# A change to a kernel

A Trainium2 kernel in raw Bass. Each change is traced through the code before it is run; then its result is given, and at the end why.

## The inputs

From the reference program:

~~~python
kernel_name = 'mk_metaformer_d2_conv_nhwc768_r2_d189d4'
~~~

The reference program's inputs, by name, type and shape:

~~~text
x: float32 [1, 32, 32, 384]
L0_conv_qkv_w: float32 [384, 1152]
L0_conv_qkv_b: float32 [1152]
L0_conv_proj_w: float32 [384, 384]
L0_conv_proj_b: float32 [384]
L0_conv_rel_pos_h: float32 [63, 32]
L0_conv_rel_pos_w: float32 [63, 32]
L0_ffn_Wr: float32 [384, 8]
L0_ffn_br: float32 [8]
L0_ffn_Wgu: float32 [8, 384, 768]
L0_ffn_bgu: float32 [8, 768]
L0_ffn_Wd: float32 [8, 384, 384]
L0_ffn_bd: float32 [8, 384]
L1_conv_w_qkv: float32 [640, 384]
L1_conv_w_out: float32 [384, 384]
L1_ffn_Wg_s: float32 [1, 384, 768]
L1_ffn_Wu_s: float32 [1, 384, 768]
L1_ffn_Wd_s: float32 [1, 768, 384]
L1_ffn_Wg_r: float32 [8, 384, 768]
L1_ffn_Wu_r: float32 [8, 384, 768]
L1_ffn_Wd_r: float32 [8, 768, 384]
L1_ffn_W_router: float32 [384, 8]
L1_ffn_expert_bias: float32 [8]
~~~

## The kernel

This version passes the check below. Parts that the changes do not touch are left out, as marked.

~~~python
from contextlib import ExitStack
import concourse.bass as bass
from concourse import mybir
F32 = mybir.dt.float32
I32 = mybir.dt.int32
U32 = mybir.dt.uint32
ACT = mybir.ActivationFunctionType
ALU = mybir.AluOpType
AX = mybir.AxisListType
P = 128
GRID = 32
T = GRID * GRID
NT = T // P
C = 384
KC = C // P
D = 32
G = P // D
QK_SCALE = D ** -0.5
BANK = 512
HALF = T // BANK
WIN = 7
MASKED = -float(2 ** 100)
E = 8
TOP = 2
ALPHA, LIMIT = 1.702, 7.0
ROUTED_BLOCKS = (TOP * T + E * (P - 1)) // P
REL = 2 * GRID - 1
class Steps:
    def __init__(self, eng, sem):
        self.eng, self.sem, self.n, self.off = eng, sem, 0, None
    def value(self):
        return self.n if self.off is None else self.off + self.n
    def wait(self, ins):
        self.n += 1
        ins.then_inc(self.sem, 1)
        self.eng.wait_ge(self.sem, self.value())
    def enter(self, turn, per_turn):
        self.first, self.per = self.n, per_turn
        self.off = turn * per_turn
    def leave(self, turns):
        assert self.n - self.first == self.per
        self.off = None
        self.n = self.first + self.per * turns
class Moe:
    def __init__(self, layer, inner, shared):
        self.layer, self.I, self.shared = layer, inner, shared
# ... lines 47 to 53 left out
def build(nc, x, qkv_w, qk_b, v_b, proj_w, proj_b, rel_both, Wr0, br0, Wgu0, bgu0, Wd0, bd0,
          w_qkv1, w_out1, Wg_s, Wu_s, Wd_s, Wg_r, Wu_r, Wd_r, Wr1, br1, out, stop_after=4):
    ctx = ExitStack()
    base = [nc.sbuf_base + (-nc.sbuf_base) % 64]
    top = [0]
    def sb(name, shape, dt=F32):
        size = 2 if dt == mybir.dt.bfloat16 else 4
        for n in shape[1:]:
            size *= n
        t = nc.alloc_sbuf_tensor_at(name, shape, dt, offset=base[0])
        base[0] += size + (-size) % 64
        top[0] = max(top[0], base[0])
        return t
# ... lines 67 to 69 left out
    with ctx:
        def sem(name):
            return ctx.enter_context(nc.semaphore(name))
        X = sb("X", [P, NT, C])
        Xn = sb("Xn", [P, NT, C])
        expS = nc.alloc_sbuf_tensor_at("expS", [P, 4, 2 * BANK], F32, offset=base[0] - 4 * NT * C)
        base[0] += 4 * (4 * 2 * BANK - NT * C)
        XnT = sb("XnT", [P, KC, T])
        ident = sb("ident", [P, P])
        before = sb("before", [P, P])
# ... lines 80 to 103 left out
        place = sb("place", [P, NT, E])
# ... lines 105 to 110 left out
        ord_i = [sb(f"ord_i{n}", [P, 32], I32) for n in range(2)]
        end_i = [sb(f"end_i{n}", [P, 16], I32) for n in range(2)]
        shared_base = base[0]
        Wqkv = sb("Wqkv", [P, KC, 3 * C])
        Wproj = sb("Wproj", [P, KC, C])
        qk_bias = sb("qk_bias", [P, 2 * KC])
        v_bias = sb("v_bias", [P, C])
        p_bias = sb("p_bias", [P, C])
        relh_bd = sb("relh_bd", [P, REL, G])
        relw_bd = sb("relw_bd", [P, REL, G])
        rel_t = sb("rel_t", [P, 2, REL])
        qT = sb("qT", [P, KC, T])
        kT = sb("kT", [P, KC, T])
        relhT = sb("relhT", [P, KC, T])
        relwT = sb("relwT", [P, KC, T])
        V = sb("V", [P, NT, C])
        Qa = sb("Qa", [P, 2, G, T])
        Ka = sb("Ka", [P, 2, G, T])
        key_const = Qa[:, 1, 0, :]
        mask_const = Qa[:, 1, 1, :]
        nmax = sb("nmax", [P, KC, G * NT])
        recip = sb("recip", [P, BANK])
        attT = XnT
        base[0] = shared_base
        Wgu, Wd, bgu, bd = [], [], [], []
        for m in moes:
            base[0] = shared_base
# ... lines 138 to 145 left out
        base[0] = max(base[0], shared_base + 4 * (2 * KC * 2 * 768 + 2 * 6 * C))
# ... lines 147 to 156 left out
        PS = ctx.enter_context(nc.psum_tensor("PS", [P, 8, BANK], F32))
        xs = nc.dram_tensor("block_rows_in", [(NT + ROUTED_BLOCKS) * P, C], F32, kind="Internal").ap()
        ys = nc.dram_tensor("block_rows_out", [(NT + ROUTED_BLOCKS) * P, C], F32, kind="Internal").ap()
        key_rows = nc.dram_tensor("key_rows", [P, T], F32, kind="Internal").ap()
        mask_rows = nc.dram_tensor("mask_rows", [P, T], F32, kind="Internal").ap()
        x_in = sem("x_in")
        const_in = sem("const_in")
        pool_const = sem("pool_const")
        rel_in = sem("rel_in")
        rel_ready = sem("rel_ready")
        const_stored = sem("const_stored")
        wqkv_in = [sem("wqkv0_in"), sem("wqkv1_in")]
        dve_step = sem("dve_step")
        pool_step = sem("pool_step")
# ... lines 171 to 176 left out
        job_psum = sem("job_psum")
        job_act = sem("job_act")
        job_dve = sem("job_dve")
        aug_in = [sem("aug_in0"), sem("aug_in1")]
        aug_const_in = sem("aug_const_in")
        max_psum = sem("max_psum")
        max_done = sem("max_done")
        nmax_psum = sem("nmax_psum")
        nmax_act = sem("nmax_act")
        score_psum = sem("score_psum")
        exp_done = sem("exp_done")
        pv_done = sem("pv_done")
# ... lines 189 to 216 left out
        added = sem("added")
        out_done = sem("out_done")
        block = ctx.enter_context(nc.Block())
        per_row = 16 * G
        AUG_COUNT = [[4 * per_row, 4 * per_row, 8 * per_row], [10 * per_row, 5 * per_row, 11 * per_row]]
        JOBS = [2 * KC * HALF + NT + 16, (KC + 1) * HALF + NT]
        def jobs(layer):
            q = [("q", c, h) for c in range(KC) for h in range(HALF)]
            k = [("k", c, h) for c in range(KC if layer == 0 else 1) for h in range(HALF)]
            v = [("v", t, 0) for t in range(NT)]
            rel = [("relh", n, 0) for n in range(8)] + [("relw", n, 0) for n in range(8)]
            every = q + k + (rel if layer == 0 else []) + v
            assert len(every) == JOBS[layer]
            return every
        def by_act(kind):
            return kind in ("q", "relh")
        def units(layer):
            out = []
            for half in range(HALF):
                for kt in range(NT):
                    lo, hi = (0, NT - 1) if layer == 0 else (kt - 1, kt + 1)
                    lo, hi = max(lo, 4 * half), min(hi, 4 * half + 3)
                    if lo <= hi:
                        out.append((half, kt, (lo - 4 * half) * P, (hi + 1 - 4 * half) * P))
            return out
        U = [len(units(0)), len(units(1))]
        PV_BEFORE = [0, KC * U[0]]
        TILES = G * NT
        def keys_of(layer, qt):
            return (0, T) if layer == 0 else (max(qt - 1, 0) * P, min(qt + 2, NT) * P)
        def tiles_at(layer, u):
            return range(TILES * u // U[layer], TILES * (u + 1) // U[layer])
        for layer in range(2):
            assert tiles_at(layer, U[layer] // 2)[0] == TILES // 2
        def evacuated(eng, layer, n):
            done = jobs(0) if layer else []
            mine = done + jobs(layer)[:n + 1]
            kind = jobs(layer)[n][0]
            count = sum(by_act(j[0]) == by_act(kind) for j in mine)
            eng.wait_ge(job_act if by_act(kind) else job_dve, count)
        def flat(bank, banks):
            return PS[:, bank:bank + banks, :].rearrange("p b n -> p (b n)")
        @block.sync
        def _(sp):
# ... lines 261 to 267 left out
            for layer in range(2):
# ... lines 269 to 276 left out
                else:
                    sp.wait_ge(y_psum, moes[0].blocks)
                    sp.wait_ge(added, 8)
                    sp.dma_start(Wqkv[:, :, 0:C + 2 * P], w_qkv1.rearrange("(k p) n -> p k n", p=P)).then_inc(wqkv_in[1], 16)
                    sp.dma_start(Wproj[:, :, :], w_out1.rearrange("(k p) n -> p k n", p=P)).then_inc(wqkv_in[1], 16)
                if layer == 0:
                    sp.wait_ge(pool_const, 2)
                    sp.dma_start(key_rows[D:P, :], key_const[D:P, :]).then_inc(const_stored, 16)
                    sp.dma_start(mask_rows[D:3 * D, :], mask_const[D:3 * D, :]).then_inc(const_stored, 16)
                    sp.wait_ge(const_stored, 32)
                for s in range(2 if layer == 0 else 1):
                    for g in range(G):
                        sp.dma_start(Ka[D:P, s, g, :], key_rows[D:P, :]).then_inc(aug_const_in, 16)
                if layer == 1:
                    for s in range(2):
                        for g in range(G):
                            sp.dma_start(Qa[D:3 * D, s, g, :], mask_rows[D:3 * D, :]).then_inc(aug_const_in, 16)
                before_v = len(jobs(layer)) - NT
                evacuated(sp, layer, before_v - 1)
                evacuated(sp, layer, [n for n in range(before_v)
                                      if by_act(jobs(layer)[n][0]) != by_act(jobs(layer)[before_v - 1][0])][-1])
                for c in range(KC):
                    s = c % 2
                    if c >= 2:
                        sp.wait_ge(pv_done, PV_BEFORE[layer] + U[layer] * (c - 1))
                    for g in range(G):
                        rows = slice(D * g, D * g + D)
                        sp.dma_start(Qa[0:D, s, g, :], qT[rows, c, :]).then_inc(aug_in[s], 16)
                        if layer == 0:
                            sp.dma_start(Qa[D:2 * D, s, g, :], relhT[g:P:G, c, :]).then_inc(aug_in[s], 16)
                            sp.dma_start(Qa[2 * D:3 * D, s, g, :], relwT[g:P:G, c, :]).then_inc(aug_in[s], 16)
                            sp.dma_start(Ka[0:D, s, g, :], kT[rows, c, :]).then_inc(aug_in[s], 16)
                        elif c == 0:
                            sp.dma_start(Ka[0:D, 0, g, :], kT[rows, 0, :]).then_inc(aug_in[s], 16)
                if stop_after == 2 * layer + 1:
                    break
                m = moes[layer]
# ... lines 314 to 323 left out
                def load(b):
                    sp.dma_start(xb[:, b % 2, :], xs[bass.ds(b * P, P), :]).then_inc(xb_in[b % 2], 16)
                def load_waiting(b, par):
                    sp.wait_ge(bT_psum, m.blocks_before + b - 1)
                    sp.dma_start(xb[:, par, :], xs[bass.ds(b * P, P), :]).then_inc(xb_in[par], 16)
                def store(b, par):
                    sp.wait_ge(y_dve, m.blocks_before + b + 1)
                    sp.dma_start(ys[bass.ds(b * P, P), :], yb[:, par, :]).then_inc(y_stored[par], 16)
# ... lines 332 to 337 left out
                def step(b, par, more=True):
                    if more:
                        load_waiting(b + 2, par)
                    store(b, par)
                def steps(lo, hi):
                    for b in range(lo, hi):
                        step(b, b % 2, b + 2 < m.blocks)
# ... lines 345 to 365 left out
        def _(pool):
# ... lines 367 to 373 left out
            st.wait(pool.affine_select(out=before[:, :], in_=ones[:, :], compare_op=ALU.is_gt, fill=0.0,
                                       base=0, pattern=[[1, P]], channel_multiplier=-1))
            st.wait(pool.iota(iota_e[:, :], pattern=[[1, E]], base=0, channel_multiplier=0,
                              allow_small_or_imprecise_dtypes=True))
            st.wait(pool.iota(iota_blk[:, :], pattern=[[1, 32]], base=0, channel_multiplier=0,
                              allow_small_or_imprecise_dtypes=True))
            st.wait(pool.iota(thresholds[:, :], pattern=[[P, 8]], base=0, channel_multiplier=0,
                              allow_small_or_imprecise_dtypes=True))
            st.wait(pool.memset(thresholds[:, 0:1], -1.0))
            pool.sem_inc(pool_const, 1)
            kc = key_const.rearrange("p (h w) -> p h w", w=GRID)
            st.wait(pool.memset(key_const, 0.0))
            st.wait(pool.affine_select(out=kc[D:2 * D], in_=kc[D:2 * D], compare_op=ALU.not_equal, fill=1.0,
                                       base=-(GRID - 1), pattern=[[1, GRID], [0, GRID]], channel_multiplier=1))
            st.wait(pool.affine_select(out=kc[2 * D:3 * D], in_=kc[2 * D:3 * D], compare_op=ALU.not_equal, fill=1.0,
                                       base=-(GRID - 1), pattern=[[0, GRID], [1, GRID]], channel_multiplier=1))
            st.wait(pool.memset(key_const[3 * D:3 * D + 1, :], 1.0))
            st.wait(pool.memset(mask_const, 0.0))
            mc = mask_const.rearrange("p (h w) -> p h w", w=GRID)
            for lo, hi, start, slope in ((0, 3, 0, 0), (3, 28, 0, 1), (28, 32, 25, 0)):
                n = hi - lo
                for rows, by_row in ((slice(D, 2 * D), True), (slice(2 * D, 3 * D), False)):
# ... lines 396 to 403 left out
            pool.wait_ge(rel_in, 16 * G)
            for g in range(G):
                rows = slice(D * g, D * g + D)
                st.wait(pool.tensor_copy(relh_bd[rows, :, g], rel_t[rows, 0, :]))
                st.wait(pool.tensor_copy(relw_bd[rows, :, g], rel_t[rows, 1, :]))
            pool.sem_inc(rel_ready, 1)
            for layer in range(2):
                if stop_after <= 2 * layer + 1:
                    break
                m = moes[layer]
                pool.wait_ge(proj_psum, NT * (layer + 1))
# ... lines 415 to 422 left out
                WIN_LOAD = 16 * (3 if m.shared else 4)
# ... lines 424 to 468 left out
        def _(act):
            def ln_and_transposes(n):
                act.wait_ge(var_ready, n + 1)
                act.activation(std[:, :], var_eps[:, :], ACT.Sqrt).then_inc(std_ready, 1)
                for j in range(0, 6, 2):
                    act.wait_ge(xT_psum, 6 * n + j + 1)
                    act.activation(XnT[:, j // 2, (j % 2) * BANK:(j % 2 + 1) * BANK], PS[:, j, :],
                                   ACT.Copy).then_inc(xT_act, 1)
            for layer in range(2):
                ln_and_transposes(2 * layer)
                act.wait_ge(wqkv_in[layer], 16 * (5 if layer == 0 else 2))
                for n, (kind, a, b) in enumerate(jobs(layer)):
                    if not by_act(kind):
                        continue
                    act.wait_ge(job_psum, JOBS[0] * layer + n + 1)
                    bank = n % 8
                    if kind == "q":
                        dst = qT[:, a, b * BANK:(b + 1) * BANK]
                        if layer == 0:
                            act.activation(dst, PS[:, bank, :], ACT.Identity, bias=qk_bias[:, a:a + 1]).then_inc(job_act, 1)
                        else:
                            act.activation(dst, PS[:, bank, :], ACT.Copy).then_inc(job_act, 1)
                    else:
                        for c in range(KC):
                            last = act.activation(
                                relhT[:, c, a * P:(a + 1) * P].rearrange("p (h w) -> p h w", w=GRID),
                                PS[:, bank, 0:4 * KC * GRID].rearrange("p (h c w) -> p h c w", h=4, c=KC)[:, :, c, :],
                                ACT.Copy)
                        last.then_inc(job_act, 1)
                base = PV_BEFORE[layer]
                def chunk_exps(c, first):
                    n = c + KC * layer
                    act.wait_ge(nmax_psum, n + 1)
                    for g in range(G):
                        last = act.activation(Qa[3 * D:P, bass.ds(c % 2, 1), g, :].rearrange("p a n -> p (a n)"),
                                              PS[D * g:D * g + D, 4:6, :].rearrange("p b n -> p (b n)"), ACT.Copy)
                    last.then_inc(nmax_act, 1)
                    def unit_exps(unit, par, lo, hi, skip):
                        for pair in range(2):
                            done = c * (2 * U[layer]) + unit * 2 + (2 * base + pair + 1)
                            act.wait_ge(score_psum, done)
                            if pair == 0 and not skip:
                                act.wait_ge(pv_done, c * U[layer] + unit + (base - 1))
                            act.activation(expS[:, 2 * par + pair, :].rearrange("p (b n) -> p b n", b=2)[:, :, lo:hi],
                                           PS[:, 2 * pair:2 * pair + 2, lo:hi], ACT.Exp).then_inc(exp_done, 1)
                    if layer == 0:
                        if first:
                            unit_exps(0, 0, 0, BANK, True)
                            unit_exps(1, 1, 0, BANK, True)
                        with act.Fori(1 if first else 0, U[0] // 2) as i:
                            unit_exps(i * 2, 0, 0, BANK, False)
                            unit_exps(i * 2 + 1, 1, 0, BANK, False)
                    else:
                        for unit, (half, kt, lo, hi) in enumerate(units(1)):
                            unit_exps(unit, unit % 2, lo, hi, False)
# ... lines 524 to 534 left out
                def copy_xT(b, par):
                    act.wait_ge(bT_psum, b + (o + 1))
                    if not (isinstance(b, int) and b < 2):
                        act.wait_ge(gu_psum, b + (o - 1))
                    act.activation(xbT[:, par].rearrange("p k n -> p (k n)"), PS[:, 6, 0:C], ACT.Copy).then_inc(bT_act, 1)
# ... lines 540 to 575 left out
        def _(dve):
            st = Steps(dve, dve_step)
            def layernorm(n, eps):
# ... lines 579 to 592 left out
                for j in range(1, 6, 2):
                    dve.wait_ge(xT_psum, 6 * n + j + 1)
                    dve.tensor_copy(XnT[:, j // 2, (j % 2) * BANK:(j % 2 + 1) * BANK], PS[:, j, :]).then_inc(xT_dve, 1)
            for layer in range(2):
                layernorm(2 * layer, 1e-6)
                dve.wait_ge(wqkv_in[layer], 16 * (5 if layer == 0 else 2))
                if layer == 0:
                    st.wait(dve.tensor_tensor(X[:, :, :], X[:, :, :],
                                              p_bias[:, :].rearrange("p (a c) -> p a c", a=1).broadcast_to([P, NT, C]),
                                              ALU.add))
                for n, (kind, a, b) in enumerate(jobs(layer)):
                    if by_act(kind):
                        continue
                    dve.wait_ge(job_psum, JOBS[0] * layer + n + 1)
                    bank = n % 8
                    if kind == "k":
                        bias = qk_bias[:, KC + a:KC + a + 1] if layer == 0 else 0.0
                        dve.tensor_scalar(kT[:, a, b * BANK:(b + 1) * BANK], PS[:, bank, :], bias, QK_SCALE,
                                          ALU.add, ALU.mult).then_inc(job_dve, 1)
                    elif kind == "v":
                        if layer == 0:
                            dve.tensor_tensor(V[:, a, :], PS[:, bank, 0:C], v_bias[:, :], ALU.add).then_inc(job_dve, 1)
                        else:
                            dve.tensor_copy(V[:, a, 0:P], PS[:, bank, 0:P]).then_inc(job_dve, 1)
                    else:
                        for c in range(KC):
                            last = dve.tensor_copy(
                                relwT[:, c, :].rearrange("p (h w) -> p w h", w=GRID)[:, 4 * a:4 * a + 4, :],
                                PS[:, bank, 0:4 * KC * GRID].rearrange("p (w c h) -> p w c h", w=4, c=KC)[:, :, c, :])
                        last.then_inc(job_dve, 1)
                def maxima(c, part):
                    with dve.Fori(0, TILES // 2 // NT) as i:
                        for qt in range(NT):
                            t = i * NT + (part * TILES // 2 + qt)
                            dve.wait_ge(max_psum, t + (TILES * (KC * layer + c) + 1))
                            lo, hi = keys_of(layer, qt)
                            if c == 0:
                                pair = (i * NT + (part * TILES // 2 + qt)) % 3
                                src = PS[:, bass.ds(pair * 2, 2), :] if layer == 0 else PS[:, bass.ds(pair * 2, 1), 0:hi - lo]
                            else:
                                src = PS[:, 4:6, :] if layer == 0 else PS[:, 4 + qt % 2, 0:hi - lo]
                            dve.tensor_reduce(nmax[:, c, bass.ds(t, 1)], src, axis=AX.X if layer and c else AX.XY,
                                              op=ALU.max, negate=True).then_inc(max_done, 1)
# ... lines 636 to 724 left out
                def hidden(b, par):
                    I = m.I
# ... lines 727 to 795 left out
        def _(pe):
# ... lines 797 to 806 left out
            for layer in range(2):
# ... lines 808 to 810 left out
                for n, (kind, a, b) in enumerate(jobs(layer)):
# ... lines 812 to 823 left out
                    else:
# ... lines 825 to 827 left out
                        table = relh_bd if kind == "relh" else relw_bd
                        for r in range(4):
                            i = 4 * a + r
                            rhs = (qT[:, :, i * GRID:(i + 1) * GRID] if kind == "relh" else
                                   qT[:, :, :].rearrange("p c (h w) -> p c h w", w=GRID)[:, :, :, i])
                            last = pe.matmul(PS[:, bank, r * KC * GRID:(r + 1) * KC * GRID].rearrange("p (c n) -> p c n", c=KC),
                                             table[:, i:i + GRID, :].rearrange("p j g -> p (j g)"), rhs, start=r == 0, stop=r == 3, skip_group_check=True)
                    last.then_inc(job_psum, 1)
                njobs = len(jobs(layer))
                for n in range(njobs - 8, njobs):
                    evacuated(pe, layer, n)
                pe.wait_ge(aug_const_in, 16 * (8 if layer == 0 else 8 + 12))
                def wait_aug(c):
                    pe.wait_ge(aug_in[c % 2], AUG_COUNT[layer][c])
                def max_tile(c, t):
                    g, qt = t // NT, t % NT
                    number = TILES * (KC * layer + c) + t
                    lo, hi = keys_of(layer, qt)
                    if c == 0:
                        bank = 2 * (t % 3)
                        if t >= 3:
                            pe.wait_ge(max_done, number - 2)
                    else:
                        bank = 4 if layer == 0 else 4 + qt % 2
                        pe.wait_ge(max_done, number if layer == 0 or t == 0 else number - 1)
                    for k0 in range(lo, hi, BANK):
                        k1 = min(k0 + BANK, hi)
                        last = pe.matmul(PS[:, bank + (k0 - lo) // BANK, 0:k1 - k0], Qa[0:3 * D, c % 2, g, qt * P:(qt + 1) * P],
                                         Ka[0:3 * D, c % 2 if layer == 0 else 0, g, k0:k1], start=True, stop=True)
                    last.then_inc(max_psum, 1)
                def maxima_rows(c):
                    pe.wait_ge(max_done, TILES * (KC * layer + c + 1))
                    for qt in range(NT):
                        for g in range(G):
                            col = NT * g + qt
                            last = pe.matmul(PS[D * g:D * g + D, 4 + qt // 4, (qt % 4) * P:(qt % 4 + 1) * P],
                                             nmax[:, c, col:col + 1].broadcast_to([P, D]), ident[:, :],
                                             start=qt % 4 == 0, stop=qt % 4 == 3, skip_group_check=True)
                    last.then_inc(nmax_psum, 1)
                    pe.wait_ge(nmax_act, KC * layer + c + 1)
                def scores(c, u, pair):
                    half, kt, lo, hi = units(layer)[u]
                    use = 2 * (PV_BEFORE[layer] + U[layer] * c + u) + pair
                    if use >= 2:
                        pe.wait_ge(exp_done, use - 1)
                    for j in range(2):
                        g = 2 * pair + j
                        last = pe.matmul(PS[:, 2 * pair + j, lo:hi],
                                         Ka[:, c % 2 if layer == 0 else 0, g, kt * P:(kt + 1) * P],
                                         Qa[:, c % 2, g, half * BANK + lo:half * BANK + hi], start=True, stop=True)
                    last.then_inc(score_psum, 1)
                def weighted(c, u):
                    half, kt, lo, hi = units(layer)[u]
                    first, last_one = u % (U[layer] // 2) == 0, (u + 1) % (U[layer] // 2) == 0
                    pe.wait_ge(exp_done, 2 * (PV_BEFORE[layer] + U[layer] * c + u + 1))
                    if first and (layer or c or half):
                        pe.wait_ge(norm_done, 2 * (KC * layer + c) + half)
                    probs = [expS[:, 2 * (u % 2) + g // 2, (g % 2) * BANK + lo:(g % 2) * BANK + hi] for g in range(G)]
                    for g in range(G):
                        vcol = P * c + D * g if layer == 0 else D * g
                        pe.matmul(PS[D * g:D * g + D, 6, lo:hi], V[:, kt, vcol:vcol + D], probs[g],
                                  start=first, stop=last_one, skip_group_check=True)
                    for g in range(G):
                        last = pe.matmul(PS[D * g:D * g + D, 7, lo:hi], ones[:, 0:D], probs[g],
                                         start=first, stop=last_one, skip_group_check=True)
                    last.then_inc(pv_done, 1)
                wait_aug(0)
                for t in range(TILES):
                    max_tile(0, t)
                for c in range(KC):
                    maxima_rows(c)
                    if c + 1 < KC:
                        wait_aug(c + 1)
                    scores(c, 0, 0)
                    scores(c, 0, 1)
                    for u in range(U[layer]):
                        tiles = list(tiles_at(layer, u)) if c + 1 < KC else []
                        if u + 1 < U[layer]:
                            scores(c, u + 1, 0)
                        for t in tiles[:len(tiles) // 2]:
                            max_tile(c + 1, t)
                        if u + 1 < U[layer]:
                            scores(c, u + 1, 1)
                        for t in tiles[len(tiles) // 2:]:
                            max_tile(c + 1, t)
                        weighted(c, u)
                pe.wait_ge(norm_done, 2 * KC * (layer + 1))
                for t in range(NT):
                    if t >= 6:
# ... lines 917 to 938 left out
                WIN_LOAD = 16 * (3 if m.shared else 4)
# ... lines 940 to 997 left out
_OUT = ((1, 32, 32, 384), "float32")
def kernel(**inputs):
# ... lines 1000 to 1019 left out
    args = {k: nc.dram_tensor(f"in_{k}", v.shape, mybir.dt.from_np(v.dtype), kind="ExternalInput").ap()
            for k, v in arrays.items()}
    out = nc.dram_tensor("out_0", (T, C), mybir.dt.from_np(np.dtype(_OUT[1])), kind="ExternalOutput").ap()
# ... lines 1023 to 1026 left out
~~~

## The check

Each version is built for the chip and then run in the instruction-level simulator with its race detector on. The run must end, and the outputs must be finite and agree with the reference within bounds. A version can fail by a data race, a semaphore race, a deadlock, NaN or inf, wrong values, a read of memory that it has not written, or a refusal by the build. The simulator fills memory that was never written with NaN and refuses most reads of bytes that still belong to an earlier tile.

## Change 1, to the kernel above

~~~diff
--- before.py
+++ after.py
@@ -2,6 +2,7 @@
 import concourse.bass as bass
 from concourse import mybir
 F32 = mybir.dt.float32
+F32R = mybir.dt.float32r
 I32 = mybir.dt.int32
 U32 = mybir.dt.uint32
 ACT = mybir.ActivationFunctionType
@@ -16,6 +17,7 @@
 D = 32
 G = P // D
 QK_SCALE = D ** -0.5
+REL_SCALE = D ** 0.5
 BANK = 512
 HALF = T // BANK
 WIN = 7
@@ -73,6 +75,7 @@
         X = sb("X", [P, NT, C])
         Xn = sb("Xn", [P, NT, C])
         expS = nc.alloc_sbuf_tensor_at("expS", [P, 4, 2 * BANK], F32, offset=base[0] - 4 * NT * C)
+        xn_end = base[0]
         base[0] += 4 * (4 * 2 * BANK - NT * C)
         XnT = sb("XnT", [P, KC, T])
         ident = sb("ident", [P, P])
@@ -111,7 +114,6 @@
         ord_i = [sb(f"ord_i{n}", [P, 32], I32) for n in range(2)]
         end_i = [sb(f"end_i{n}", [P, 16], I32) for n in range(2)]
         shared_base = base[0]
-        Wqkv = sb("Wqkv", [P, KC, 3 * C])
         Wproj = sb("Wproj", [P, KC, C])
         qk_bias = sb("qk_bias", [P, 2 * KC])
         v_bias = sb("v_bias", [P, C])
@@ -119,18 +121,23 @@
         relh_bd = sb("relh_bd", [P, REL, G])
         relw_bd = sb("relw_bd", [P, REL, G])
         rel_t = sb("rel_t", [P, 2, REL])
-        qT = sb("qT", [P, KC, T])
-        kT = sb("kT", [P, KC, T])
-        relhT = sb("relhT", [P, KC, T])
-        relwT = sb("relwT", [P, KC, T])
         V = sb("V", [P, NT, C])
-        Qa = sb("Qa", [P, 2, G, T])
-        Ka = sb("Ka", [P, 2, G, T])
-        key_const = Qa[:, 1, 0, :]
-        mask_const = Qa[:, 1, 1, :]
         nmax = sb("nmax", [P, KC, G * NT])
         recip = sb("recip", [P, BANK])
         attT = XnT
+        parts_base = base[0]
+        QA = sb("QA", [P, 2, G, T], F32R)
+        KA = sb("KA", [P, 2, G, T], F32R)
+        QKB = sb("QKB", [P, 2, 2, G, T], F32R)
+        assert base[0] <= nc.sbuf_usable_end, base[0]
+        part = {}
+        for n, name in enumerate(("q_hi", "q_lo", "k_hi", "k_lo", "rh_hi", "rh_lo", "rw_hi", "rw_lo")):
+            part[name] = nc.alloc_sbuf_tensor_at(f"part_{name}", [P, KC, T], F32R, offset=parts_base + n * 4 * KC * T)
+        spare = parts_base + 4 * (2 * 2 * G * T + 2 * G * T)
+        q32 = nc.alloc_sbuf_tensor_at("q32", [P, KC, T], F32, offset=spare)
+        key_const = nc.alloc_sbuf_tensor_at("key_const", [P, T], F32, offset=spare + 4 * KC * T)
+        Wqkv = nc.alloc_sbuf_tensor_at("Wqkv", [P, KC, 3 * C], F32, offset=spare + 4 * G * T)
+        mask_const = nc.alloc_sbuf_tensor_at("mask_const", [P, T], F32, offset=xn_end)
         base[0] = shared_base
         Wgu, Wd, bgu, bd = [], [], [], []
         for m in moes:
@@ -159,6 +166,7 @@
         ys = nc.dram_tensor("block_rows_out", [(NT + ROUTED_BLOCKS) * P, C], F32, kind="Internal").ap()
         key_rows = nc.dram_tensor("key_rows", [P, T], F32, kind="Internal").ap()
         mask_rows = nc.dram_tensor("mask_rows", [P, T], F32, kind="Internal").ap()
+        part_rows = {name: nc.dram_tensor(f"rows_{name}", [KC, P, T], F32, kind="Internal").ap() for name in part}
         x_in = sem("x_in")
         const_in = sem("const_in")
         pool_const = sem("pool_const")
@@ -177,8 +185,12 @@
         job_psum = sem("job_psum")
         job_act = sem("job_act")
         job_dve = sem("job_dve")
-        aug_in = [sem("aug_in0"), sem("aug_in1")]
-        aug_const_in = sem("aug_const_in")
+        hi_act = sem("hi_act")
+        q_split = sem("q_split")
+        parts_stored = sem("parts_stored")
+        a_in = [sem("a_in0"), sem("a_in1")]
+        b_in = [sem("b_in0"), sem("b_in1")]
+        qb_zeroed = sem("qb_zeroed")
         max_psum = sem("max_psum")
         max_done = sem("max_done")
         nmax_psum = sem("nmax_psum")
@@ -217,19 +229,23 @@
         added = sem("added")
         out_done = sem("out_done")
         block = ctx.enter_context(nc.Block())
-        per_row = 16 * G
-        AUG_COUNT = [[4 * per_row, 4 * per_row, 8 * per_row], [10 * per_row, 5 * per_row, 11 * per_row]]
+        A_DMAS = [[28, 28, 24], [24, 12, 8]]
+        B_DMAS = [[20, 20, 16], [12, 4, 4]]
+        def placed(dmas, layer, c):
+            return 16 * sum(dmas[la][ch] for la in range(2) for ch in range(KC)
+                            if (la, ch) <= (layer, c) and ch % 2 == c % 2)
+        HI_JOBS = 16 + KC * HALF
         JOBS = [2 * KC * HALF + NT + 16, (KC + 1) * HALF + NT]
         def jobs(layer):
             q = [("q", c, h) for c in range(KC) for h in range(HALF)]
             k = [("k", c, h) for c in range(KC if layer == 0 else 1) for h in range(HALF)]
             v = [("v", t, 0) for t in range(NT)]
             rel = [("relh", n, 0) for n in range(8)] + [("relw", n, 0) for n in range(8)]
-            every = q + k + (rel if layer == 0 else []) + v
+            every = q + (rel if layer == 0 else []) + k + v
             assert len(every) == JOBS[layer]
             return every
         def by_act(kind):
-            return kind in ("q", "relh")
+            return kind == "q"
         def units(layer):
             out = []
             for half in range(HALF):
@@ -239,6 +255,11 @@
                     if lo <= hi:
                         out.append((half, kt, (lo - 4 * half) * P, (hi + 1 - 4 * half) * P))
             return out
+        def rel_views(kind, half, a, bank):
+            src = PS[:, bank, 0:4 * KC * GRID].rearrange("p (r c n) -> p c r n", r=4, c=KC)
+            if kind == "relh":
+                return part[f"rh_{half}"][:, :, a * P:(a + 1) * P].rearrange("p c (r n) -> p c r n", r=4), src
+            return part[f"rw_{half}"][:, :, :].rearrange("p c (n r) -> p c r n", r=GRID)[:, :, 4 * a:4 * a + 4, :], src
         U = [len(units(0)), len(units(1))]
         PV_BEFORE = [0, KC * U[0]]
         TILES = G * NT
@@ -284,30 +305,62 @@
                     sp.dma_start(key_rows[D:P, :], key_const[D:P, :]).then_inc(const_stored, 16)
                     sp.dma_start(mask_rows[D:3 * D, :], mask_const[D:3 * D, :]).then_inc(const_stored, 16)
                     sp.wait_ge(const_stored, 32)
-                for s in range(2 if layer == 0 else 1):
+                chunks = {"q": KC, "rh": KC, "rw": KC, "k": KC if layer == 0 else 1}
+                sp.wait_ge(q_split, KC * (layer + 1))
+                kinds = [j[0] for j in jobs(layer)]
+                for name, kind in (("q", None), ("rh", "relh"), ("rw", "relw"), ("k", "k")):
+                    if kind and kind not in kinds:
+                        continue
+                    if kind:
+                        evacuated(sp, layer, len(kinds) - 1 - kinds[::-1].index(kind))
+                    n = chunks[name]
+                    for half in ("hi", "lo"):
+                        sp.dma_start(part_rows[f"{name}_{half}"][0:n].rearrange("c p t -> p c t"),
+                                     part[f"{name}_{half}"][:, 0:n, :].bitcast(F32)).then_inc(parts_stored, 16)
+                sp.wait_ge(parts_stored, 16 * (8 if layer == 0 else 12))
+                def place(dst, src, done):
+                    sp.dma_start(dst.bitcast(F32), src).then_inc(done, 16)
+                def head(name, c, g):
+                    rows = slice(D * g, D * g + D) if name[0] in "qk" else slice(g, P, G)
+                    return part_rows[name][c, rows, :]
+                def place_a(c):
+                    s, done, n = c % 2, a_in[c % 2], 0
                     for g in range(G):
-                        sp.dma_start(Ka[D:P, s, g, :], key_rows[D:P, :]).then_inc(aug_const_in, 16)
-                if layer == 1:
-                    for s in range(2):
-                        for g in range(G):
-                            sp.dma_start(Qa[D:3 * D, s, g, :], mask_rows[D:3 * D, :]).then_inc(aug_const_in, 16)
-                before_v = len(jobs(layer)) - NT
-                evacuated(sp, layer, before_v - 1)
-                evacuated(sp, layer, [n for n in range(before_v)
-                                      if by_act(jobs(layer)[n][0]) != by_act(jobs(layer)[before_v - 1][0])][-1])
-                for c in range(KC):
-                    s = c % 2
-                    if c >= 2:
-                        sp.wait_ge(pv_done, PV_BEFORE[layer] + U[layer] * (c - 1))
+                        todo = [(QA[0:D, s, g, :], head("q_hi", c, g)), (QA[3 * D:P, s, g, :], head("q_lo", c, g))]
+                        if layer == 0:
+                            todo += [(QA[D:2 * D, s, g, :], head("rh_hi", c, g)), (QA[2 * D:3 * D, s, g, :], head("rw_hi", c, g))]
+                        elif c < 2:
+                            todo += [(QA[D:3 * D, s, g, :], mask_rows[D:3 * D, :])]
+                        if layer == 0 or c == 0:
+                            todo += [(KA[0:D, s, g, :], head("k_hi", c, g)), (KA[3 * D:P, s, g, :], head("k_hi", c, g))]
+                            if c < 2:
+                                todo += [(KA[D:3 * D, s, g, :], key_rows[D:3 * D, :])]
+                        for dst, src in todo:
+                            place(dst, src, done)
+                        n += len(todo)
+                    assert n == A_DMAS[layer][c], n
+                def place_b(c):
+                    s, done, n = c % 2, b_in[c % 2], 0
                     for g in range(G):
-                        rows = slice(D * g, D * g + D)
-                        sp.dma_start(Qa[0:D, s, g, :], qT[rows, c, :]).then_inc(aug_in[s], 16)
+                        todo = [(QKB[0:D, s, 0, g, :], head("q_hi", c, g))]
                         if layer == 0:
-                            sp.dma_start(Qa[D:2 * D, s, g, :], relhT[g:P:G, c, :]).then_inc(aug_in[s], 16)
-                            sp.dma_start(Qa[2 * D:3 * D, s, g, :], relwT[g:P:G, c, :]).then_inc(aug_in[s], 16)
-                            sp.dma_start(Ka[0:D, s, g, :], kT[rows, c, :]).then_inc(aug_in[s], 16)
-                        elif c == 0:
-                            sp.dma_start(Ka[0:D, 0, g, :], kT[rows, 0, :]).then_inc(aug_in[s], 16)
+                            todo += [(QKB[D:2 * D, s, 0, g, :], head("rh_lo", c, g)), (QKB[2 * D:3 * D, s, 0, g, :], head("rw_lo", c, g))]
+                        if layer == 0 or c == 0:
+                            todo += [(QKB[0:D, s, 1, g, :], head("k_lo", c, g))]
+                            if c < 2:
+                                todo += [(QKB[D:P, s, 1, g, :], key_rows[D:P, :])]
+                        for dst, src in todo:
+                            place(dst, src, done)
+                        n += len(todo)
+                    assert n == B_DMAS[layer][c], n
+                place_a(0)
+                place_b(0)
+                place_a(1)
+                sp.wait_ge(job_psum, JOBS[0] if layer == 0 else JOBS[0] + JOBS[1])
+                place_b(1)
+                sp.wait_ge(pv_done, PV_BEFORE[layer] + U[layer])
+                place_a(2)
+                place_b(2)
                 if stop_after == 2 * layer + 1:
                     break
                 m = moes[layer]
@@ -381,15 +434,15 @@
                               allow_small_or_imprecise_dtypes=True))
             st.wait(pool.memset(thresholds[:, 0:1], -1.0))
             pool.sem_inc(pool_const, 1)
-            kc = key_const.rearrange("p (h w) -> p h w", w=GRID)
-            st.wait(pool.memset(key_const, 0.0))
+            kc = key_const[:, :].rearrange("p (h w) -> p h w", w=GRID)
+            st.wait(pool.memset(key_const[:, :], 0.0))
             st.wait(pool.affine_select(out=kc[D:2 * D], in_=kc[D:2 * D], compare_op=ALU.not_equal, fill=1.0,
                                        base=-(GRID - 1), pattern=[[1, GRID], [0, GRID]], channel_multiplier=1))
             st.wait(pool.affine_select(out=kc[2 * D:3 * D], in_=kc[2 * D:3 * D], compare_op=ALU.not_equal, fill=1.0,
                                        base=-(GRID - 1), pattern=[[0, GRID], [1, GRID]], channel_multiplier=1))
             st.wait(pool.memset(key_const[3 * D:3 * D + 1, :], 1.0))
-            st.wait(pool.memset(mask_const, 0.0))
-            mc = mask_const.rearrange("p (h w) -> p h w", w=GRID)
+            st.wait(pool.memset(mask_const[:, :], 0.0))
+            mc = mask_const[:, :].rearrange("p (h w) -> p h w", w=GRID)
             for lo, hi, start, slope in ((0, 3, 0, 0), (3, 28, 0, 1), (28, 32, 25, 0)):
                 n = hi - lo
                 for rows, by_row in ((slice(D, 2 * D), True), (slice(2 * D, 3 * D), False)):
@@ -404,10 +457,16 @@
             pool.wait_ge(rel_in, 16 * G)
             for g in range(G):
                 rows = slice(D * g, D * g + D)
-                st.wait(pool.tensor_copy(relh_bd[rows, :, g], rel_t[rows, 0, :]))
-                st.wait(pool.tensor_copy(relw_bd[rows, :, g], rel_t[rows, 1, :]))
+                st.wait(pool.tensor_scalar(relh_bd[rows, :, g], rel_t[rows, 0, :], REL_SCALE, None, ALU.mult))
+                st.wait(pool.tensor_scalar(relw_bd[rows, :, g], rel_t[rows, 1, :], REL_SCALE, None, ALU.mult))
             pool.sem_inc(rel_ready, 1)
             for layer in range(2):
+                if layer == 1 and stop_after > 2:
+                    pool.wait_ge(added, NT)
+                    for rows in (slice(D, 2 * D), slice(2 * D, 3 * D)):
+                        for s in range(2):
+                            st.wait(pool.memset(QKB[rows, s, 0].rearrange("p g t -> p (g t)").bitcast(F32), 0.0))
+                    pool.sem_inc(qb_zeroed, 1)
                 if stop_after <= 2 * layer + 1:
                     break
                 m = moes[layer]
@@ -478,29 +537,32 @@
                 ln_and_transposes(2 * layer)
                 act.wait_ge(wqkv_in[layer], 16 * (5 if layer == 0 else 2))
                 for n, (kind, a, b) in enumerate(jobs(layer)):
-                    if not by_act(kind):
+                    if kind == "v":
                         continue
                     act.wait_ge(job_psum, JOBS[0] * layer + n + 1)
                     bank = n % 8
+                    cols = slice(b * BANK, (b + 1) * BANK)
                     if kind == "q":
-                        dst = qT[:, a, b * BANK:(b + 1) * BANK]
                         if layer == 0:
-                            act.activation(dst, PS[:, bank, :], ACT.Identity, bias=qk_bias[:, a:a + 1]).then_inc(job_act, 1)
+                            act.activation(q32[:, a, cols], PS[:, bank, :], ACT.Identity, bias=qk_bias[:, a:a + 1]).then_inc(job_act, 1)
                         else:
-                            act.activation(dst, PS[:, bank, :], ACT.Copy).then_inc(job_act, 1)
-                    else:
-                        for c in range(KC):
-                            last = act.activation(
-                                relhT[:, c, a * P:(a + 1) * P].rearrange("p (h w) -> p h w", w=GRID),
-                                PS[:, bank, 0:4 * KC * GRID].rearrange("p (h c w) -> p h c w", h=4, c=KC)[:, :, c, :],
-                                ACT.Copy)
-                        last.then_inc(job_act, 1)
+                            act.activation(q32[:, a, cols], PS[:, bank, :], ACT.Copy).then_inc(job_act, 1)
+                        continue
+                    if kind == "k":
+                        if layer == 0:
+                            act.activation(part["k_hi"][:, a, cols], PS[:, bank, :], ACT.Identity,
+                                           bias=qk_bias[:, KC + a:KC + a + 1]).then_inc(hi_act, 1)
+                        else:
+                            act.activation(part["k_hi"][:, a, cols], PS[:, bank, :], ACT.Copy).then_inc(hi_act, 1)
+                        continue
+                    dst, src = rel_views(kind, "hi", a, bank)
+                    act.activation(dst, src, ACT.Copy).then_inc(hi_act, 1)
                 base = PV_BEFORE[layer]
                 def chunk_exps(c, first):
                     n = c + KC * layer
                     act.wait_ge(nmax_psum, n + 1)
                     for g in range(G):
-                        last = act.activation(Qa[3 * D:P, bass.ds(c % 2, 1), g, :].rearrange("p a n -> p (a n)"),
+                        last = act.activation(QKB[3 * D:P, bass.ds(c % 2, 1), 0, g, :].rearrange("p a n -> p (a n)"),
                                               PS[D * g:D * g + D, 4:6, :].rearrange("p b n -> p (b n)"), ACT.Copy)
                     last.then_inc(nmax_act, 1)
                     def unit_exps(unit, par, lo, hi, skip):
@@ -510,7 +572,7 @@
                             if pair == 0 and not skip:
                                 act.wait_ge(pv_done, c * U[layer] + unit + (base - 1))
                             act.activation(expS[:, 2 * par + pair, :].rearrange("p (b n) -> p b n", b=2)[:, :, lo:hi],
-                                           PS[:, 2 * pair:2 * pair + 2, lo:hi], ACT.Exp).then_inc(exp_done, 1)
+                                           PS[:, 2 * pair:2 * pair + 2, lo:hi], ACT.Exp, scale=QK_SCALE).then_inc(exp_done, 1)
                     if layer == 0:
                         if first:
                             unit_exps(0, 0, 0, BANK, True)
@@ -600,26 +662,35 @@
                     st.wait(dve.tensor_tensor(X[:, :, :], X[:, :, :],
                                               p_bias[:, :].rearrange("p (a c) -> p a c", a=1).broadcast_to([P, NT, C]),
                                               ALU.add))
+                rounded = 0
                 for n, (kind, a, b) in enumerate(jobs(layer)):
-                    if by_act(kind):
+                    bank = n % 8
+                    cols = slice(b * BANK, (b + 1) * BANK)
+                    if kind == "q":
+                        if b == HALF - 1:
+                            dve.wait_ge(job_act, HALF * (KC * layer + a + 1))
+                            st.wait(dve.tensor_copy(part["q_hi"][:, a, :], q32[:, a, :]))
+                            dve.tensor_tensor(part["q_lo"][:, a, :], q32[:, a, :], part["q_hi"][:, a, :].bitcast(F32),
+                                              ALU.subtract).then_inc(q_split, 1)
                         continue
-                    dve.wait_ge(job_psum, JOBS[0] * layer + n + 1)
-                    bank = n % 8
-                    if kind == "k":
-                        bias = qk_bias[:, KC + a:KC + a + 1] if layer == 0 else 0.0
-                        dve.tensor_scalar(kT[:, a, b * BANK:(b + 1) * BANK], PS[:, bank, :], bias, QK_SCALE,
-                                          ALU.add, ALU.mult).then_inc(job_dve, 1)
-                    elif kind == "v":
+                    if kind == "v":
+                        dve.wait_ge(job_psum, JOBS[0] * layer + n + 1)
                         if layer == 0:
                             dve.tensor_tensor(V[:, a, :], PS[:, bank, 0:C], v_bias[:, :], ALU.add).then_inc(job_dve, 1)
                         else:
                             dve.tensor_copy(V[:, a, 0:P], PS[:, bank, 0:P]).then_inc(job_dve, 1)
+                        continue
+                    rounded += 1
+                    dve.wait_ge(hi_act, HI_JOBS * layer + rounded)
+                    if kind == "k":
+                        bias = qk_bias[:, KC + a:KC + a + 1] if layer == 0 else 0.0
+                        dve.scalar_tensor_tensor(part["k_lo"][:, a, cols], PS[:, bank, :], bias,
+                                                 part["k_hi"][:, a, cols].bitcast(F32), ALU.add,
+                                                 ALU.subtract).then_inc(job_dve, 1)
                     else:
-                        for c in range(KC):
-                            last = dve.tensor_copy(
-                                relwT[:, c, :].rearrange("p (h w) -> p w h", w=GRID)[:, 4 * a:4 * a + 4, :],
-                                PS[:, bank, 0:4 * KC * GRID].rearrange("p (w c h) -> p w c h", w=4, c=KC)[:, :, c, :])
-                        last.then_inc(job_dve, 1)
+                        dst, src = rel_views(kind, "lo", a, bank)
+                        hi, _ = rel_views(kind, "hi", a, bank)
+                        dve.tensor_tensor(dst, src, hi.bitcast(F32), ALU.subtract).then_inc(job_dve, 1)
                 def maxima(c, part):
                     with dve.Fori(0, TILES // 2 // NT) as i:
                         for qt in range(NT):
@@ -828,17 +899,14 @@
                         table = relh_bd if kind == "relh" else relw_bd
                         for r in range(4):
                             i = 4 * a + r
-                            rhs = (qT[:, :, i * GRID:(i + 1) * GRID] if kind == "relh" else
-                                   qT[:, :, :].rearrange("p c (h w) -> p c h w", w=GRID)[:, :, :, i])
+                            rhs = (q32[:, :, i * GRID:(i + 1) * GRID] if kind == "relh" else
+                                   q32[:, :, :].rearrange("p c (h w) -> p c h w", w=GRID)[:, :, :, i])
                             last = pe.matmul(PS[:, bank, r * KC * GRID:(r + 1) * KC * GRID].rearrange("p (c n) -> p c n", c=KC),
                                              table[:, i:i + GRID, :].rearrange("p j g -> p (j g)"), rhs, start=r == 0, stop=r == 3, skip_group_check=True)
                     last.then_inc(job_psum, 1)
                 njobs = len(jobs(layer))
                 for n in range(njobs - 8, njobs):
                     evacuated(pe, layer, n)
-                pe.wait_ge(aug_const_in, 16 * (8 if layer == 0 else 8 + 12))
-                def wait_aug(c):
-                    pe.wait_ge(aug_in[c % 2], AUG_COUNT[layer][c])
                 def max_tile(c, t):
                     g, qt = t // NT, t % NT
                     number = TILES * (KC * layer + c) + t
@@ -852,8 +920,8 @@
                         pe.wait_ge(max_done, number if layer == 0 or t == 0 else number - 1)
                     for k0 in range(lo, hi, BANK):
                         k1 = min(k0 + BANK, hi)
-                        last = pe.matmul(PS[:, bank + (k0 - lo) // BANK, 0:k1 - k0], Qa[0:3 * D, c % 2, g, qt * P:(qt + 1) * P],
-                                         Ka[0:3 * D, c % 2 if layer == 0 else 0, g, k0:k1], start=True, stop=True)
+                        last = pe.matmul(PS[:, bank + (k0 - lo) // BANK, 0:k1 - k0], QA[:, c % 2, g, qt * P:(qt + 1) * P],
+                                         KA[:, c % 2 if layer == 0 else 0, g, k0:k1], start=True, stop=True)
                     last.then_inc(max_psum, 1)
                 def maxima_rows(c):
                     pe.wait_ge(max_done, TILES * (KC * layer + c + 1))
@@ -872,9 +940,12 @@
                         pe.wait_ge(exp_done, use - 1)
                     for j in range(2):
                         g = 2 * pair + j
-                        last = pe.matmul(PS[:, 2 * pair + j, lo:hi],
-                                         Ka[:, c % 2 if layer == 0 else 0, g, kt * P:(kt + 1) * P],
-                                         Qa[:, c % 2, g, half * BANK + lo:half * BANK + hi], start=True, stop=True)
+                        ks, keys = c % 2 if layer == 0 else 0, slice(kt * P, (kt + 1) * P)
+                        queries = slice(half * BANK + lo, half * BANK + hi)
+                        pe.matmul(PS[:, 2 * pair + j, lo:hi], KA[:, ks, g, keys], QA[:, c % 2, g, queries],
+                                  start=True, stop=False)
+                        last = pe.matmul(PS[:, 2 * pair + j, lo:hi], QKB[:, ks, 1, g, keys], QKB[:, c % 2, 0, g, queries],
+                                         start=False, stop=True)
                     last.then_inc(score_psum, 1)
                 def weighted(c, u):
                     half, kt, lo, hi = units(layer)[u]
@@ -891,26 +962,29 @@
                         last = pe.matmul(PS[D * g:D * g + D, 7, lo:hi], ones[:, 0:D], probs[g],
                                          start=first, stop=last_one, skip_group_check=True)
                     last.then_inc(pv_done, 1)
-                wait_aug(0)
+                pe.wait_ge(a_in[0], placed(A_DMAS, layer, 0))
                 for t in range(TILES):
                     max_tile(0, t)
                 for c in range(KC):
                     maxima_rows(c)
+                    pe.wait_ge(b_in[c % 2], placed(B_DMAS, layer, c))
                     if c + 1 < KC:
-                        wait_aug(c + 1)
+                        pe.wait_ge(a_in[(c + 1) % 2], placed(A_DMAS, layer, c + 1))
                     scores(c, 0, 0)
                     scores(c, 0, 1)
                     for u in range(U[layer]):
                         tiles = list(tiles_at(layer, u)) if c + 1 < KC else []
-                        if u + 1 < U[layer]:
-                            scores(c, u + 1, 0)
-                        for t in tiles[:len(tiles) // 2]:
+                        more = u + 1 < U[layer]
+                        for n, t in enumerate(tiles[:2]):
+                            if more:
+                                scores(c, u + 1, n)
                             max_tile(c + 1, t)
-                        if u + 1 < U[layer]:
-                            scores(c, u + 1, 1)
-                        for t in tiles[len(tiles) // 2:]:
+                        for pair in range(len(tiles[:2]), 2):
+                            if more:
+                                scores(c, u + 1, pair)
+                        weighted(c, u)
+                        for t in tiles[2:]:
                             max_tile(c + 1, t)
-                        weighted(c, u)
                 pe.wait_ge(norm_done, 2 * KC * (layer + 1))
                 for t in range(NT):
                     if t >= 6:
~~~

### Trace

1. The hunks in order.
 - Constants: `F32R` and `REL_SCALE = D ** 0.5`; `xn_end` marks the end of `Xn`.
 - SBUF: `Wqkv`, `qT`, `kT`, `relhT`, `relwT`, `Qa`, `Ka` go. `QA`, `KA`, `QKB`, eight `part` buffers, `q32`, `key_const`, `Wqkv`, `mask_const` arrive, many overlapping.
 - DRAM `part_rows`; semaphores `hi_act`, `q_split`, `parts_stored`, `a_in`, `b_in`, `qb_zeroed` replace `aug_in` and `aug_const_in`.
 - Counts `A_DMAS`, `B_DMAS`, `placed`, `HI_JOBS`; job order becomes q, rel, k, v; `by_act` is q only; `rel_views` is new.
 - SP: parts stored to DRAM, then `place_a` and `place_b`.
 - Pool: constants in new buffers, scaled tables, and a layer-1 zeroing of `QKB`.
 - ACT: high halves; the maximum goes to `QKB`; `Exp` takes a scale.
 - DVE: low halves.
 - PE: rel reads `q32`; scores are two matmuls; max tiles read 128 rows; tile order and waits change.

2. Layout, in KiB past `parts_base`. `QA` is 2·4·1024·4 bytes = 32, at 0..32; `KA` 32..64; `QKB` 64..128, so `QKB[:, 0]` is 64..96 and `QKB[:, 1]` is 96..128. The parts are 12 each, 0..96. `spare` is 4·(16384+8192) bytes = 96. So `q32` is 96..108, `key_const` 108..112, `Wqkv` 112..125.5. All three lie inside `QKB[:, 1]`, and `QKB[:, 1, 0]` (96..112) is exactly `q32` plus `key_const`. Growth over the old region is 131072 − 114688 − 13824 = 2560 bytes. The total cannot be formed because declarations are left out.

3. `mask_const` at `xn_end`: `Xn` is 12 KiB and `expS` starts with it and takes 16 KiB, so `mask_const` is the last 4 KiB of `expS`. Its reader DMA is closed by `sp.wait_ge(const_stored, 32)`, and the first exponentials depend on `a_in`, issued later. This closes.

4. Do the placements overwrite parts still in use? Layer 0 stores 8 parts: `16 * 8`. Layer 1 stores q and k halves: 4 more, 12 in all. `q_split` precedes each store, `evacuated` also precedes the rh, rw and k stores, and `parts_stored` precedes `place_a(0)`. `place_b(1)` covers `Wqkv` and `q32`, and waits `job_psum` at 36 in layer 0, which ends the PE reads. Closed for SP.

5. DMA counts. Layer 0, c=0, A: 2+2+3 = 7 per head, 28; c=2: 6, 24. Layer 1: 6, 3, 2 per head, giving 24, 12, 8. B: 5, 5, 4 then 3, 1, 1 per head, giving 20, 20, 16, 12, 4, 4. All match. `placed` sums chunks of equal parity. c=2 is issued only after `pv_done` passes all of chunk 0, so a wait for c=0 cannot be met by c=2.

6. PSUM job banks. For rel and k, ACT reads first and raises `hi_act`; DVE waits `HI_JOBS * layer + rounded` (22 = 16+6 in layer 0) and reads second; `job_dve` then frees the bank for PE through `evacuated`. For q, `job_act` frees it, and DVE waits 2, 4, 6, then 8, 10, 12. The PE waits before rel jobs (825 to 827) are left out, so whether they cover the last q job is not shown.

7. Operands. `scalar_tensor_tensor` has one PSUM tensor input, within the limit the Trainium skill states in the PSUM page. Pool operands are all SBUF. DMA into `F32R` uses `.bitcast(F32)` on fp32 rows, so no cast on SP arises. Rules for f32r matmul operands beyond that: the Trainium skill does not say.

8. Arithmetic. Rows of `QA·KA` give q_hi·k_hi, rel_hi, q_lo·k_hi; `QKB` gives q_hi·k_lo, rel_lo and the negated maximum against the row of ones at 3D. The tables times √32 and `scale=QK_SCALE` cancel. The rounded maximum shifts numerator and denominator alike. Sound for layer 0.

9. Layer 1: who writes `QKB[D:3D, s, 0]`? `place_b` writes those rows only under `if layer == 0`. In layer 1 they come from Pool: `pool.wait_ge(added, NT)`, four memsets (rows D:2D for s=0, 1, then 2D:3D), then `pool.sem_inc(qb_zeroed, 1)`. Who waits on `qb_zeroed`? The semaphore is new, so only added lines can name it, and those are its declaration and this increment. There is no wait.

10. Does another chain order it? PE waits `b_in`, raised by SP DMAs. SP waits `q_split`, `job_dve`, `parts_stored`, `job_psum`, none raised by Pool after the memsets. ACT waits `nmax_psum`, from PE. Pool's own `st.wait` uses `pool_step`, which orders Pool alone. The next printed Pool line is `pool.wait_ge(proj_psum, NT * (layer + 1))`, which makes Pool wait for PE, the opposite direction. So `scores(0, 0, 0)` of layer 1 reads `QKB[:, 0, 0, g, queries]` on all 128 partitions, unordered with the memset of rows 32..95.

11. A second meeting with the same memset: in layer 1 ACT writes `q32[:, a, cols]`, 96..108 KiB on all partitions, which is `QKB[:, 1, 0]` for heads 0 to 2. ACT's waits (`wqkv_in[1]`, `job_psum`) come from SP and PE. SP's load follows `added` ≥ 8, the same event that releases Pool. So the s=1 memset and the `q32` writes both follow `added` with nothing between them. DVE's and SP's reads of memory there have the same gap. If the memset came first, `q32` would refill those rows, and chunk 1 would multiply leftover q values by the key constants; if it came later, it could zero q before its split.

12. Remaining places. The reordered `weighted` in layer 1 has U=10; at u=4 tiles 12..15 exist, 14 and 15 issued after `weighted(c, 4)`, which waits on exponentials, not on maxima. No cycle appears. The main MoE buffers are released by `y_psum` and `added` before layer 1 uses the region, though many of their lines are left out.

13. Weighing. The unordered Pool memset against ACT's `q32` writes comes first in layer 1, followed by the PE read of `QKB` slot 0. Neither has an ordering line on any schedule, so a race detector should see it whatever the timing. The leftover q values in chunk 1's rows would be a fault as well, but later. The build rules for f32r are the residual uncertainty. A data race is the forecast.

Verdict before the run: it fails with a data race (chance of passing: 4 in 100).

### Result

The version failed with a data race.

~~~text
RaceCondition: Single-core race (core 0)
WRITE(q32_117) without proper synchronization with prior op WRITE(QKB_108) which is Pool instruction #107, but this WRITE is only synchronized with Pool instructions through #41.
Prior Instruction I-854 :  PL Memset wait:S[pool_step]>=36 out=[dt.float32@QKB_108_set+532480:[[16384, 32], [1, 4096]]] mode=Const constant=0  update:S[pool_step]++1
Current Instruction I-1346 : ACT Activation wait:S[job_psum]>=37 out=[dt.float32@q32_117_set:[[3072, 128], [1, 512]]] in=[dt.float32@PS_set:[[4096, 128], [1, 512]], 0, 1, 0] func=ActivationFunctionType.Copy  update:S[job_act]++1
~~~

## Trying a fix

Steps 9 to 11 found this: Pool #107, offset 532480, is the memset of `QKB` rows 32 to 63, s=1; `job_psum`>=37 marks layer 1's first `q32` write. Pool must wait for the last `q_split`, and PE for `qb_zeroed`, covering both meetings.

~~~diff
--- before.py
+++ after.py
@@ -464,4 +464,5 @@
                 if layer == 1 and stop_after > 2:
                     pool.wait_ge(added, NT)
+                    pool.wait_ge(q_split, 2 * KC)
                     for rows in (slice(D, 2 * D), slice(2 * D, 3 * D)):
                         for s in range(2):
@@ -963,4 +964,6 @@
                                          start=first, stop=last_one, skip_group_check=True)
                     last.then_inc(pv_done, 1)
+                if layer == 1:
+                    pe.wait_ge(qb_zeroed, 1)
                 pe.wait_ge(a_in[0], placed(A_DMAS, layer, 0))
                 for t in range(TILES):
~~~

The sixth `q_split` follows every `q32` write and read, so the memsets come after them, and PE reads the rows only after `qb_zeroed`. SP fills rows 0 to 31 and ACT rows 96 to 127, so neither meets the zeroed rows. DVE reaches `q_split` without Pool in the printed lines, so no cycle appears. What remains is a fault later in layer 1, in numerical bounds or in left-out lines, which the race hid. A pass is likely. Chance of passing: 83 in 100.

The patched version passed the check.

The pass confirms the two waits together; the patched version was not run on a chip. They cure the fault: zeroing follows the last `q_split`, and PE follows `qb_zeroed`. No run tested the PE wait alone. More is ordered than needed: the s=0 memsets share no bytes with `q32`, and the first max tiles read only `QA` and `KA`. Those overlaps are given up; the PE wait could stand before `scores(c, 0, 0)`.

## Why change 1 failed

The deciding rule, from the message and the code: when two engines access the same bytes and one of them writes, a chain of waits must order the two accesses, and an increment orders nothing until an engine waits on it. Pool's s=1 memset and ACT's layer-1 writes of `q32` had no such chain. Before the change `qT` shared no bytes with `Qa`, Pool wrote nothing into `Qa` in layer 1, and SP filled the mask rows by DMAs that PE awaited through `aug_const_in`.

A chip could be harmed, depending on timing: the Trainium skill's big-picture page calls unsynced concurrent access a real hazard. A memset that finishes before ACT's writes leaves q values for chunk 1, while one between those writes and the split can zero q (not run).

The trace in hindsight. Step 11 decided it: the s=1 memset against ACT's `q32` writes, both following `added`. Step 9 supplied the increment that nobody waits on.

One clause of step 11 is false: "DVE's and SP's reads of memory there have the same gap". It holds for DVE, which reads `q32`. SP's layer-1 stores into `part_rows` read only q and k parts, 0..48 KiB, below `QKB` at 64 KiB.

The counts in steps 2, 5 and 12 (2560 bytes, the DMA totals, U=10) recount correctly. The unordered PE read in step 10 is a second real fault in the code; no run reported it, and the patched version closes it with the PE wait on `qb_zeroed`. Step 1's summary gives ACT the high halves, but the high half of q is written by DVE's `tensor_copy`. Steps 6 and 12 rested partly on left-out lines.

To carry over. When a change zeroes a buffer from another engine and overlays that buffer on scratch memory, check that a chain of waits orders every consumer after the zeroing, and that another chain orders the zeroing after the last use of the scratch.
